# A change to a kernel

A Trainium2 kernel in Tile for eight cores. Each change is traced through the code before it is run; then its result is given, and at the end why.

## The kernel

This version passes the check below.

~~~python
import numpy as np
import ml_dtypes
import concourse.bass as bass
import concourse.replica_groups as rg
from concourse import mybir
from concourse.libnrt import PhysicalAddress
F32 = mybir.dt.float32
BF = mybir.dt.bfloat16
I32 = mybir.dt.int32
ENG = mybir.EngineType
ACTF = mybir.ActivationFunctionType
ALU = mybir.AluOpType
NE = 16
def input_shard_spec():
    return {"L0_attn_x": (("core_a", "core_b", "hbm"), None, None)}
def _consts():
    p = np.arange(128)
    tok = (2 * p[None] + np.arange(2)[:, None]).reshape(-1).astype(np.float32)
    ident = np.eye(128, dtype=np.float32)
    src = (p // 16) * 16 + (p % 16 + 8) % 16
    perm = np.zeros((128, 128), np.float32)
    perm[src, p] = 1.0
    c1 = np.concatenate([ident, perm], axis=1)
    inv = 1.0 / (10000.0 ** (np.arange(0, 16, 2, dtype=np.float32) / np.float32(16)))
    ang = inv[p % 8][:, None].astype(np.float32) * tok[None]
    sgn = np.where(p % 16 < 8, -1.0, 1.0)[:, None]
    mA = (p % 32 < 16).astype(np.float32)[:, None]
    c2 = np.concatenate([np.cos(ang), np.sin(ang) * sgn, mA, 1 - mA], axis=1)
    e2 = np.zeros((128, 128), np.float32)
    e2[2] = 1.0
    e3 = np.zeros((128, 128), np.float32)
    e3[3] = 1.0
    ones = np.zeros((128, 64), np.float32)
    ones[:, 0:16] = 1.0
    ones[:, 48:64] = 1.0
    tri = (p[:, None] < p[None, :]).astype(np.float32)
    iot = np.broadcast_to(np.repeat(np.arange(64, dtype=np.float32) - 128.0, NE)[None], (128, 64 * NE))
    c3 = np.concatenate([e2, e3, ones, tri, np.ones((128, 128), np.float32)], axis=1)
    return [c.astype(ml_dtypes.bfloat16) for c in (c1, c2, c3, iot)]
def _phys(arm, k=0):
    logical0 = arm.logical - arm.logical % 8
    return rg.logical_to_physical_core_id(logical0 + k, arm.node_id_4)
def kernel(tc, ins, outs):
    nc = tc.nc
    out = outs[0]
    V, A, G, T = nc.vector, nc.scalar, nc.gpsimd, nc.tensor
    cds = [nc.inline_tensor(c, name=f"cd{i}") for i, c in enumerate(_consts())]
    x = ins["L0_attn_x"]
    xr = x[:, :, :].flatten_outer_dims().rearrange("(b p n) d -> p b n d", p=128, n=2)
    with tc.sbuf_pool(name="w", bufs=1) as w, tc.sbuf_pool(name="s", bufs=2) as s, \
         tc.psum_pool(name="pO", bufs=1) as pO, tc.psum_pool(name="pm", bufs=3) as pm:
        every = w.tile([128, 8, 2, 2, 256], BF, name="every")
        xt = w.tile([128, 4, 256], BF, name="xt")
        c1 = w.tile([128, 256], BF, name="c1")
        c2 = w.tile([128, 514], BF, name="c2")
        c3 = w.tile([128, 576], BF, name="c3")
        c4 = w.tile([128, 64, NE], BF, name="c4")
        wn = w.tile([128, 4, 2, 256], BF, name="wn")
        R = w.tile([128, 256], BF, name="R")
        gn = w.tile([16, 256], BF, name="gn")
        guw = w.tile([128, 2, NE, 256], BF, name="guw")
        dnw = w.tile([128, NE, 256], BF, name="dnw")
        gh = w.tile([128, 2, 256], BF, name="gh")
        vp = w.tile([128, 4, 8, 2, 32], BF, name="vp")
        wrm = w.tile([128, 256], BF, name="wrm")
        nhalf = w.tile([128, 2], F32, name="nhalf")
        xT = w.tile([128, 2, 512], BF, name="xT")
        WT = w.tile([128, 2, 2, 2, 2, 128], BF, name="WT")
        WT2 = w.tile([128, 2, 2, 256], BF, name="WT2")
        mk = w.tile([128, 2], F32, name="mk")
        bT = w.tile([128, 2, 4], F32, name="bT")
        bTb = w.tile([128, 2, 4], BF, name="bTb")
        brot = w.tile([128, 2, 4], F32, name="brot")
        qks = [w.tile([128, 2, 2, 256], BF, name=f"qk{b}") for b in range(2)]
        qms = [w.tile([128, 2, 2, 256], BF, name=f"qm{b}") for b in range(2)]
        Ps = [[w.tile([128, 2, 4, 512], BF, name=f"P{b}{c}") for c in range(2)] for b in range(2)]
        aTs = [w.tile([128, 2, 256], BF, name=f"aT{b}") for b in range(2)]
        rds = w.tile([128, 2, 2, 256], F32, name="rds")
        GT = w.tile([128, 2, 32], BF, name="GT")
        GWT = w.tile([128, 2, 32], BF, name="GWT")
        x1b = w.tile([128, 4, 256], BF, name="x1b")
        OH = w.tile([128, 4, 64, NE], BF, name="OH")
        OHW = w.tile([128, 4, 64, NE], BF, name="OHW")
        cw = w.tile([128, 4, NE], BF, name="cw")
        msk = w.tile([128, 4, NE], BF, name="msk")
        rstds = w.tile([128, 4], F32, name="rstds")
        eps = 1e-5
        ident = c1[:, 0:128]
        perm = c1[:, 128:256]
        cos = c2[:, 0:256]
        sin = c2[:, 256:512]
        E2 = c3[:, 0:128]
        E3 = c3[:, 128:256]
        on = c3[:, 256:320]
        tri = c3[:, 320:448]
        ones = c3[:, 448:576]
        def bank(tag):
            if tag == "O":
                return pO.tile([128, 512], F32, name="O")
            return pm.tile([128, 512], F32, name="ps")
        def loads():
            V.memset(R[:], 0.0)
            V.memset(wrm[:], 0.0)
            V.memset(gh[:], 0.0)
            V.memset(vp[:], 0.0)
            V.memset(nhalf[:], -0.5)
            def wload(eng, i, nme):
                eng.dma_start(out=wn[:, i], in_=ins[f"L0_attn_{nme}_w"][:, :].rearrange("(c p) d -> p c d", p=128))
            def xload(eng, b):
                eng.dma_start(out=xt[:, 2 * b:2 * b + 2].rearrange("p n d -> p (n d)"), in_=xr[:, b].rearrange("p n d -> p (n d)"))
            S_ = nc.sync
            S_.dma_start(out=c1[:], in_=cds[0][:, :])
            xload(S_, 0)
            wload(S_, 1, "k")
            wload(S_, 0, "q")
            S_.dma_start(out=c2[:], in_=cds[1][:, :])
            G.dma_start(out=gn[:], in_=ins["L0_ffn_gate_w"][:, :])
            for i, nme in enumerate(("q", "k", "v", "out")):
                G.dma_start(out=R[i:i + 1, :], in_=ins[f"L0_attn_{nme}_b"][:].rearrange("(o d) -> o d", o=1))
            wload(S_, 2, "v")
            S_.dma_start(out=c3[:], in_=cds[2][:, :])
            xload(S_, 1)
            wload(S_, 3, "out")
            S_.dma_start(out=c4[:].rearrange("p s e -> p (s e)"), in_=cds[3][:, :])
            for hc in range(2):
                S_.dma_start(out=guw[:, hc], in_=ins["L0_ffn_gate_up_proj"][:, hc * 128:(hc + 1) * 128, :].rearrange("e p f -> p e f"))
            S_.dma_start(out=dnw[:], in_=ins["L0_ffn_down_proj"][:, :, :].rearrange("e p f -> p e f"))
        def warm():
            A.preload_act_table_set("natural_log_exp_and_others")
            fill(bank("O"), 15)
        def fill(ps, n):
            for _ in range(n):
                T.matmul(ps[:, 0:256], wrm[:, 0:128], wrm[:], start=True, stop=True)
        def xtrans(b, eng, tag):
            ps = bank(tag)
            for ic in range(2):
                for n in range(2):
                    T.matmul(ps[:, ic * 256 + n * 128:ic * 256 + (n + 1) * 128], xt[:, 2 * b + n, ic * 128:(ic + 1) * 128], ident, start=True, stop=True)
            eng(xT[:, :, b * 256:(b + 1) * 256], ps[:].rearrange("p (a t) -> p a t", a=2))
        def wtrans(c, e0, e1):
            ps = pS.tile([128, 2, 512], F32, name="S")
            for ic in range(2):
                for m in (1, 0):
                    T.matmul(ps[:, ic, m * 256:(m + 1) * 256], wn[:, m, c, ic * 128:(ic + 1) * 128], c1[:], start=True, stop=True)
            e0(WT[:, c, 0].rearrange("p m r o -> p (m r o)"), ps[:, 0])
            e1(WT[:, c, 1].rearrange("p m r o -> p (m r o)"), ps[:, 1])
        def biases():
            V.tensor_copy(mk[:], c2[:, 512:514])
            ps = bank("ps")
            for c in range(2):
                T.matmul(ps[:, c * 4:c * 4 + 4], R[:, c * 128:(c + 1) * 128], ident[:, 0:4], start=True, stop=True)
            V.tensor_copy(bTb[:].rearrange("p a b -> p (a b)"), ps[:, 0:8])
            V.tensor_copy(bT[:].rearrange("p a b -> p (a b)"), ps[:, 0:8])
            T.matmul(ps[:, 16:24], perm, bTb[:].rearrange("p a b -> p (a b)"), start=True, stop=True)
            V.tensor_copy(brot[:].rearrange("p a b -> p (a b)"), ps[:, 16:24])
        def qkmm(b, c):
            out_ = []
            for m in (1, 0):
                ps = bank("ps")
                for rot in range(2):
                    for ic in range(2):
                        T.matmul(ps[:, rot * 256:(rot + 1) * 256], WT[:, c, ic, m, rot], xT[:, ic, b * 256:(b + 1) * 256], start=ic == 0, stop=ic == 1)
                out_.append(ps)
            return out_
        def rope(b, c, pss, early=False):
            qk, qm = qks[b], qms[b]
            for m, ps in zip((1, 0), pss):
                t1 = s.tile([128, 256], BF, name="t1")
                t2 = s.tile([128, 256], BF, name="t2")
                if early and m == 0:
                    u1 = s.tile([128, 256], BF, name="u1")
                    u2 = s.tile([128, 256], BF, name="u2")
                    A.activation(u1[:], ps[:, 0:256], ACTF.Identity, bias=bT[:, c, m:m + 1])
                    A.activation(u2[:], ps[:, 256:512], ACTF.Identity, bias=brot[:, c, m:m + 1])
                    V.tensor_tensor(t1[:], u1[:], cos, op=ALU.mult)
                    V.tensor_tensor(t2[:], u2[:], sin, op=ALU.mult)
                else:
                    V.scalar_tensor_tensor(t1[:], ps[:, 0:256], bT[:, c, m:m + 1], cos, op0=ALU.add, op1=ALU.mult)
                    V.scalar_tensor_tensor(t2[:], ps[:, 256:512], brot[:, c, m:m + 1], sin, op0=ALU.add, op1=ALU.mult)
                V.tensor_tensor(qk[:, m, c], t1[:], t2[:], op=ALU.add)
            for h in range(2):
                V.tensor_scalar(qm[:, c, h], qk[:, 0, c], mk[:, h:h + 1], None, op0=ALU.mult)
        def score(b, c, k):
            kc, jj = k // 2, k % 2
            qk, qm, P = qks[b], qms[b], Ps[b][c]
            S = pS.tile([128, 2, 512], F32, name="S")
            for j2 in range(2):
                j = jj * 2 + j2
                T.matmul(S[:, j2], qk[32 * j:32 * j + 32, 1, c, kc * 128:(kc + 1) * 128],
                         qm[32 * j:32 * j + 32, c].rearrange("p a t -> p (a t)"), start=True, stop=True)
            A.activation(P[:, kc, 2 * jj:2 * jj + 2], S[:], ACTF.Exp, scale=0.25)
        def pv(b, c):
            P = Ps[b][c]
            ps = bank("O")
            for kind in range(2):
                for kc in range(2):
                    for h in range(2):
                        first = (kc == 0 and h == 0)
                        last = (kc == 1 and h == 1)
                        for j in range(4):
                            rhs = P[:, kc, j, h * 256:(h + 1) * 256]
                            lhsT = on[:, h * 32:h * 32 + 32] if kind == 0 else vp[:, 2 * b + kc, 4 * c + j, h]
                            T.matmul(ps[32 * j:32 * j + 32, kind * 256:kind * 256 + 256], lhsT, rhs, start=first, stop=last)
            return ps
        def norm_a(b, c, ps):
            A.activation(rds[:, b, c], ps[:, 0:256], ACTF.Ln)
            A.activation(rds[:, b, c], rds[:, b, c], ACTF.Exp, scale=-1.0)
        def norm_v(b, c, ps):
            V.tensor_tensor(aTs[b][:, c], ps[:, 256:512], rds[:, b, c], op=ALU.mult)
        def wtrans2(m, tag, eng):
            ps = bank(tag)
            for ic in range(2):
                for oc in range(2):
                    T.matmul(ps[:, ic * 256 + oc * 128:ic * 256 + (oc + 1) * 128], wn[:, 2 + m, oc, ic * 128:(ic + 1) * 128], ident, start=True, stop=True)
            eng(WT2[:, m].rearrange("p a o -> p (a o)"), ps[:])
        def vproj(b, tag):
            ps = bank(tag)
            for n2 in range(2):
                n = 2 * b + n2
                o = ps[:, n2 * 256:n2 * 256 + 256]
                for ic in range(2):
                    T.matmul(o, xT[:, ic, n * 128:(n + 1) * 128], WT2[:, 0, ic], start=ic == 0, stop=False)
                T.matmul(o, E2, R[:], start=False, stop=True)
            psv = ps[:].rearrange("p (n a s d) -> p n a s d", n=2, a=8, s=2)
            for h in range(2):
                V.tensor_copy(vp[:, 2 * b:2 * b + 2, :, h, h * 16:h * 16 + 16], psv[:, :, :, h, :])
        def router_w1():
            gm = w.tile([16, 1], F32, name="gm")
            gc = w.tile([16, 256], F32, name="gc")
            V.tensor_reduce(gm[:], gn[:], axis=mybir.AxisListType.X, op=ALU.add)
            V.tensor_scalar(gm[:], gm[:], -1.0 / 256, None, op0=ALU.mult)
            V.tensor_scalar(gc[:], gn[:], gm[:], None, op0=ALU.add)
            V.tensor_copy(gh[0:16, 0], gc[:])
            V.tensor_tensor(gh[0:16, 1], gc[:], gh[0:16, 0], op=ALU.subtract)
        def router_w2():
            ps = bank("ps")
            for ic in range(2):
                for hl in range(2):
                    T.matmul(ps[:, ic * 32 + hl * 16:ic * 32 + hl * 16 + 16], gh[:, hl, ic * 128:(ic + 1) * 128], ident[:, 0:16], start=True, stop=True)
            V.tensor_copy(GT[:].rearrange("p a b -> p (a b)"), ps[:, 0:64])
        def router_w3():
            ps = bank("ps")
            for c in range(2):
                for oc in range(2):
                    T.matmul(ps[:, c * 32:c * 32 + 32], wn[:, 3, oc, c * 128:(c + 1) * 128], GT[:, oc], start=oc == 0, stop=oc == 1)
            gwf = w.tile([128, 2, 16], F32, name="gwf")
            gwh = w.tile([128, 2, 32], F32, name="gwh")
            V.tensor_copy(gwh[:].rearrange("p a b -> p (a b)"), ps[:, 0:64])
            V.tensor_tensor(gwf[:], gwh[:, :, 0:16], gwh[:, :, 16:32], op=ALU.add)
            V.tensor_copy(GWT[:, :, 0:16], gwf[:])
            V.tensor_tensor(GWT[:, :, 16:32], gwf[:], GWT[:, :, 0:16], op=ALU.subtract)
        def rsqrt(y, var, k):
            ve = s.tile([128, k], F32, name=f"ve{k}")
            V.tensor_scalar(ve[:], var, eps, None, op0=ALU.add)
            G.tensor_tensor(y, ve[:], nhalf[:, 0:k], op=ALU.pow)
        def proj(b, nb):
            aT = aTs[b]
            n0 = 2 * b
            pp, pr = nb(), nb()
            for q in range(2):
                ts = slice(q * 128, q * 128 + 128)
                o = pp[:, q * 256:q * 256 + 256]
                T.matmul(o, ident, xt[:, n0 + q], start=True, stop=False)
                T.matmul(o, E3, R[:], start=False, stop=False)
                for c in range(2):
                    T.matmul(o, aT[:, c, ts], WT2[:, 1, c], start=False, stop=c == 1)
            for q in range(2):
                n = n0 + q
                ts = slice(q * 128, q * 128 + 128)
                o = pr[:, q * 32:q * 32 + 32]
                for ic in range(2):
                    T.matmul(o, xT[:, ic, n * 128:(n + 1) * 128], GT[:, ic], start=ic == 0, stop=False)
                    T.matmul(o, bTb[:, ic, 3:4].to_broadcast([128, 128]), GT[:, ic], start=False, stop=False)
                for c in range(2):
                    T.matmul(o, aT[:, c, ts], GWT[:, c], start=False, stop=c == 1)
            return pp, pr
        def ln_router(b, pp, pr, late):
            n0 = 2 * b
            st = s.tile([128, 2, 6], F32, name="st2")
            mv = s.tile([128, 2, 2], F32, name="mv2")
            lh = s.tile([128, 2, 16], F32, name="lh")
            L = s.tile([128, 2, 24], F32, name="L")
            th = s.tile([128, 2, 24], F32, name="th")
            dn = s.tile([128, 2], F32, name="dn")
            nm = s.tile([128, 2], F32, name="nm")
            cm = s.tile([128, 2, 16], F32, name="cm")
            posm = s.tile([128, 2, 16], BF, name="posm")
            rstd = rstds[:, n0:n0 + 2]
            prl = pr[:, 0:64].rearrange("p (q e) -> p q e", q=2)
            for q in range(2):
                V.bn_stats(st[:, q], pp[:, q * 256:q * 256 + 256])
            for q in range(2):
                V.bn_aggr(mv[:, q], st[:, q])
            rsqrt(rstd, mv[:, :, 1], 2)
            V.tensor_copy(lh[:], prl[:, :, 0:16])
            V.tensor_tensor(L[:, :, 0:16], lh[:], prl[:, :, 16:32], op=ALU.add)
            for q in range(2):
                V.max(L[:, q, 16:24], L[:, q, 0:16])
            V.tensor_tensor(msk[:, n0:n0 + 2], L[:, :, 0:16], L[:, :, 17:18].to_broadcast([128, 2, 16]), op=ALU.is_ge)
            po = pr[:, 256:288]
            T.matmul(po[:, 0:16], tri, msk[:, n0], start=True, stop=True)
            T.matmul(po[:, 16:32], ones, msk[:, n0], start=True, stop=False)
            T.matmul(po[:, 16:32], tri, msk[:, n0 + 1], start=False, stop=True)
            V.scalar_tensor_tensor(nm[:], mv[:, :, 0], -1.0, rstd, op0=ALU.mult, op1=ALU.mult)
            V.tensor_scalar(x1b[:, n0], pp[:, 0:256], mv[:, 0, 0:1], rstd[:, 0:1], op0=ALU.subtract, op1=ALU.mult)
            if late:
                A.activation(x1b[:, n0 + 1], pp[:, 256:512], ACTF.Identity, scale=rstd[:, 1:2], bias=nm[:, 1:2])
            else:
                V.tensor_scalar(x1b[:, n0 + 1], pp[:, 256:512], mv[:, 1, 0:1], rstd[:, 1:2], op0=ALU.subtract, op1=ALU.mult)
            V.scalar_tensor_tensor(posm[:], msk[:, n0:n0 + 2], -128.0, po.rearrange("p (q e) -> p q e", q=2), op0=ALU.mult, op1=ALU.add)
            for q in range(2):
                V.tensor_tensor(OH[:, n0 + q], c4[:], posm[:, q].rearrange("p (o e) -> p o e", o=1).to_broadcast([128, 64, 16]), op=ALU.is_equal)
            return L, th, dn, cm, rstd
        def combine_w(b, r, tanh):
            L, th, dn, cm, rstd = r
            n0 = 2 * b
            V.tensor_tensor(L[:], L[:], rstd.rearrange("p (q o) -> p q o", o=1).to_broadcast([128, 2, 24]), op=ALU.mult)
            if tanh:
                A.activation(th[:], L[:], ACTF.Tanh, scale=0.5)
                V.tensor_scalar(th[:], th[:], 1.0, None, op0=ALU.add)
            else:
                A.activation(th[:], L[:], ACTF.Exp, scale=-1.0)
                V.tensor_scalar(th[:], th[:], 1.0, None, op0=ALU.add)
                V.reciprocal(th[:, :, 0:18], th[:, :, 0:18])
            V.tensor_tensor(dn[:], th[:, :, 16], th[:, :, 17], op=ALU.add)
            V.tensor_tensor(cm[:], th[:, :, 0:16], msk[:, n0:n0 + 2], op=ALU.mult)
            V.reciprocal(dn[:], dn[:])
            V.tensor_tensor(cw[:, n0:n0 + 2], cm[:], dn[:].rearrange("p (q o) -> p q o", o=1).to_broadcast([128, 2, 16]), op=ALU.mult)
        def ohw(b, q):
            n = 2 * b + q
            G.tensor_tensor(OHW[:, n], OH[:, n], cw[:, n].rearrange("p (o e) -> p o e", o=1).to_broadcast([128, 64, 16]), op=ALU.mult)
        yss = [w.tile([128, 8, 256], BF, name=f"ys{b}") for b in range(2)]
        oTs = [w.tile([128, 8, 256], BF, name=f"oT{b}") for b in range(2)]
        def gather(b, g, nb):
            n0 = 2 * b
            xg = s.tile([128, 2, 512], BF, name="xg")
            for hc, k in ((0, V.tensor_copy), (1, A.copy)):
                ps = nb()
                for n in range(2):
                    T.matmul(ps[:], x1b[:, n0 + n, hc * 128:(hc + 1) * 128], OH[:, n0 + n, :, 8 * g:8 * g + 8].rearrange("p s e -> p e s"), start=n == 0, stop=n == 1)
                k(xg[:, hc], ps[:])
            return xg
        def gu(b, g, xg, nb):
            pg, pu = nb(), nb()
            for f, ps in ((0, pg), (1, pu)):
                for e in range(8):
                    for hc in range(2):
                        T.matmul(ps[:, e * 64:(e + 1) * 64], guw[:, hc, 8 * g + e, f * 128:(f + 1) * 128], xg[:, hc, e * 64:(e + 1) * 64], start=hc == 0, stop=hc == 1)
            return pg, pu
        def act(pgu):
            ea = s.tile([128, 512], BF, name="ea")
            it = s.tile([128, 512], BF, name="it")
            A.activation(ea[:], pgu[0][:], ACTF.Silu)
            V.tensor_tensor(it[:], ea[:], pgu[1][:], op=ALU.mult)
            return it
        def down(b, g, it, nb):
            for pr, kk in ((0, A.copy), (1, V.tensor_copy)):
                ps = nb()
                for k in range(2):
                    for h in range(2):
                        e = pr * 4 + k * 2 + h
                        T.matmul(ps[h * 64:h * 64 + 64, k * 256:k * 256 + 256], it[:, e * 64:(e + 1) * 64], dnw[:, 8 * g + e], start=True, stop=True)
                kk(yss[b][:, g * 4 + pr * 2:g * 4 + pr * 2 + 2].rearrange("p a d -> p (a d)"), ps[:])
        def ohT(b, g, nb, k):
            n0 = 2 * b
            pb = nb()[:].bitcast(BF)
            for pr in range(4):
                for q in range(2):
                    for h in range(2):
                        e = 8 * g + 2 * pr + h
                        T.transpose(pb[h * 64:h * 64 + 64, pr * 256 + q * 128:pr * 256 + (q + 1) * 128], OHW[:, n0 + q, :, e], ident)
            k(oTs[b][:, 4 * g:4 * g + 4].rearrange("p a d -> p (a d)"), pb)
        def comb(b, q, nb):
            n = 2 * b + q
            z = nb()
            T.matmul(z[:, 0:256], ident, x1b[:, n], start=True, stop=False)
            for pr in range(8):
                T.matmul(z[:, 0:256], oTs[b][:, pr, q * 128:(q + 1) * 128], yss[b][:, pr], start=False, stop=pr == 7)
            return z
        def ln2(b, q, z):
            st = s.tile([128, 6], F32, name="st")
            mv = s.tile([128, 2], F32, name="mv")
            rstd = s.tile([128, 1], F32, name="rstd")
            V.bn_stats(st[:], z[:, 0:256])
            V.bn_aggr(mv[:], st[:])
            rsqrt(rstd[:], mv[:, 1:2], 1)
            V.tensor_scalar(every[:, 0, b, q], z[:, 0:256], mv[:, 0:1], rstd[:], op0=ALU.subtract, op1=ALU.mult)
        def send(k, b, q0, q1):
            for arm in tc.SwitchCoreId([ENG.Pool], n=128):
                r = arm.logical % 8
                phys, me = _phys(arm), _phys(arm, r)
                pa = PhysicalAddress.from_phys(phys, node_id=arm.node_id_4)
                if r != 0:
                    cc.remote_dma(every[:, r, b, q0:q1], every[:, 0, b, q0:q1], remote_sem=sems[k], pid=pa.pnc, routing_id=pa.rid,
                                  dma_engine_mask=rg.get_dma_mask_from_physical(me, phys))
                else:
                    cc.wait_entry_barrier(synchronizes=[every[:]])
                    n = sum(bin(rg.get_dma_mask_from_physical(_phys(arm, i), phys)).count("1") for i in range(1, 8))
                    cc.wait_inc(sems[k], n, acquire=[every[:, 1:8, b, q0:q1]])
        loads()
        with tc.collective(replica_groups=[list(range(8))], shared_outs=[every[:]], sems=3) as cc, \
             tc.manual_schedule(engines={ENG.PE, ENG.Activation, ENG.DVE, ENG.Pool}):
            sems = cc.sems
            CV, CA = V.tensor_copy, A.copy
            pmb = lambda: bank("ps")
            with tc.psum_pool(name="pS", bufs=2) as pS:
                warm()
                xtrans(0, CA, "ps")
                router_w1()
                wtrans(0, CA, CV)
                biases()
                p = qkmm(0, 0)
                rope(0, 0, p, True)
                wtrans(1, CA, CA)
                p = qkmm(0, 1)
                score(0, 0, 0)
                score(0, 0, 1)
                rope(0, 1, p, True)
                wtrans2(0, "ps", CV)
                score(0, 0, 2)
                xtrans(1, CV, "ps")
                score(0, 0, 3)
                vproj(0, "ps")
                score(0, 1, 0)
                p = qkmm(1, 0)
                score(0, 1, 1)
                od = pv(0, 0)
                rope(1, 0, p)
                score(0, 1, 2)
                norm_a(0, 0, od)
                norm_v(0, 0, od)
                score(0, 1, 3)
                vproj(1, "ps")
                wtrans2(1, "ps", CV)
                score(1, 0, 0)
                p = qkmm(1, 1)
                score(1, 0, 1)
                od = pv(0, 1)
                rope(1, 1, p)
                score(1, 0, 2)
                norm_a(0, 1, od)
                norm_v(0, 1, od)
                score(1, 0, 3)
                router_w2()
                router_w3()
                score(1, 1, 0)
                pp, pr = proj(0, pmb)
                score(1, 1, 1)
                od = pv(1, 0)
                score(1, 1, 2)
                norm_a(1, 0, od)
                norm_v(1, 0, od)
                r0 = ln_router(0, pp, pr, False)
                score(1, 1, 3)
                combine_w(0, r0, False)
                ohw(0, 0)
            od = pv(1, 1)
            norm_a(1, 1, od)
            A.preload_act_table_set("silu_and_others")
            with tc.psum_pool(name="pN", bufs=4, reuse_waits="tile") as pN:
                pnb = lambda: pN.tile([128, 512], F32, name="pn")
                xg0 = gather(0, 0, pmb)
                norm_v(1, 1, od)
                pp, pr = proj(1, pnb)
                p0 = gu(0, 0, xg0, pmb)
                ohw(0, 1)
                xg1 = gather(0, 1, pnb)
                r1 = ln_router(1, pp, pr, True)
                i0 = act(p0)
                p1 = gu(0, 1, xg1, pnb)
                down(0, 0, i0, pmb)
                combine_w(1, r1, True)
                ohw(1, 0)
                i1 = act(p1)
                ohw(1, 1)
                xg2 = gather(1, 0, pnb)
                down(0, 1, i1, pmb)
                p2 = gu(1, 0, xg2, pnb)
                xg3 = gather(1, 1, pnb)
                ohT(0, 0, pmb, CV)
                ohT(0, 1, pmb, CA)
                i2 = act(p2)
                p3 = gu(1, 1, xg3, pnb)
                down(1, 0, i2, pmb)
                i3 = act(p3)
                z0 = comb(0, 0, pnb)
                z1 = comb(0, 1, pnb)
                ohT(1, 0, pmb, CV)
                down(1, 1, i3, pmb)
                ohT(1, 1, pnb, CA)
                ln2(0, 0, z0)
                ln2(0, 1, z1)
                z0 = comb(1, 0, pnb)
                z1 = comb(1, 1, pnb)
                ln2(1, 0, z0)
                ln2(1, 1, z1)
                send(0, 0, 0, 2)
                send(1, 1, 0, 1)
                send(2, 1, 1, 2)
            pid = nc.sync.partition_id()
            outr = out[:, :, :].flatten_outer_dims().rearrange("(r b p n) d -> p r b n d", p=128, b=2, n=2)
            with tc.If(pid == 0):
                nc.sync.dma_start(out=outr[:, :, 0].rearrange("p r n d -> p r (n d)"), in_=every[:, :, 0].rearrange("p r n d -> p r (n d)"))
                for n in range(2):
                    nc.sync.dma_start(out=outr[:, :, 1, n], in_=every[:, :, 1, n])
~~~

## The check

Each version is built for the chip and then run in the instruction-level simulator with its race detector on. The run must end, and the outputs must be finite and agree with the reference within bounds. A version can fail by a data race, a semaphore race, a deadlock, NaN or inf, wrong values, a read of memory that it has not written, or a refusal by the build. The simulator fills memory that was never written with NaN and refuses most reads of bytes that still belong to an earlier tile. Tile gives a tile its slot at its first write; tiles of one tag take their slots in the order in which the code first writes them, while other ready work may be reordered; a deadlock over slots is found when the kernel is built.

## Change 1, to the kernel above

~~~diff
--- before.py
+++ after.py
@@ -26,17 +26,17 @@
     sgn = np.where(p % 16 < 8, -1.0, 1.0)[:, None]
     mA = (p % 32 < 16).astype(np.float32)[:, None]
     c2 = np.concatenate([np.cos(ang), np.sin(ang) * sgn, mA, 1 - mA], axis=1)
-    e2 = np.zeros((128, 128), np.float32)
-    e2[2] = 1.0
-    e3 = np.zeros((128, 128), np.float32)
-    e3[3] = 1.0
+    rows = np.zeros((128, 4, 128), np.float32)
+    for r in range(4):
+        rows[r, r] = 1.0
     ones = np.zeros((128, 64), np.float32)
     ones[:, 0:16] = 1.0
     ones[:, 48:64] = 1.0
     tri = (p[:, None] < p[None, :]).astype(np.float32)
     iot = np.broadcast_to(np.repeat(np.arange(64, dtype=np.float32) - 128.0, NE)[None], (128, 64 * NE))
-    c3 = np.concatenate([e2, e3, ones, tri, np.ones((128, 128), np.float32)], axis=1)
-    return [c.astype(ml_dtypes.bfloat16) for c in (c1, c2, c3, iot)]
+    c3 = np.concatenate([ones, tri, np.ones((128, 128), np.float32)], axis=1)
+    c0 = np.concatenate([rows.reshape(128, 512)], axis=1)
+    return [c.astype(ml_dtypes.bfloat16) for c in (c1, c2, c3, iot, c0)]
 def _phys(arm, k=0):
     logical0 = arm.logical - arm.logical % 8
     return rg.logical_to_physical_core_id(logical0 + k, arm.node_id_4)
@@ -49,11 +49,12 @@
     xr = x[:, :, :].flatten_outer_dims().rearrange("(b p n) d -> p b n d", p=128, n=2)
     with tc.sbuf_pool(name="w", bufs=1) as w, tc.sbuf_pool(name="s", bufs=2) as s, \
          tc.psum_pool(name="pO", bufs=1) as pO, tc.psum_pool(name="pm", bufs=3) as pm:
-        every = w.tile([128, 8, 2, 2, 256], BF, name="every")
+        ev = [w.tile([128, 8, 2, 256], BF, name="ev0"), w.tile([128, 8, 256], BF, name="ev1"), w.tile([128, 8, 256], BF, name="ev2")]
         xt = w.tile([128, 4, 256], BF, name="xt")
         c1 = w.tile([128, 256], BF, name="c1")
+        c0 = w.tile([128, 4, 128], BF, name="c0")
         c2 = w.tile([128, 514], BF, name="c2")
-        c3 = w.tile([128, 576], BF, name="c3")
+        c3 = w.tile([128, 320], BF, name="c3")
         c4 = w.tile([128, 64, NE], BF, name="c4")
         wn = w.tile([128, 4, 2, 256], BF, name="wn")
         R = w.tile([128, 256], BF, name="R")
@@ -68,11 +69,10 @@
         WT = w.tile([128, 2, 2, 2, 2, 128], BF, name="WT")
         WT2 = w.tile([128, 2, 2, 256], BF, name="WT2")
         mk = w.tile([128, 2], F32, name="mk")
-        bT = w.tile([128, 2, 4], F32, name="bT")
         bTb = w.tile([128, 2, 4], BF, name="bTb")
-        brot = w.tile([128, 2, 4], F32, name="brot")
-        qks = [w.tile([128, 2, 2, 256], BF, name=f"qk{b}") for b in range(2)]
-        qms = [w.tile([128, 2, 2, 256], BF, name=f"qm{b}") for b in range(2)]
+        Rr = w.tile([128, 256], BF, name="Rr")
+        qks = [[w.tile([128, 2, 256], BF, name=f"qk{b}{c}") for c in range(2)] for b in range(2)]
+        qms = [[w.tile([128, 2, 256], BF, name=f"qm{b}{c}") for c in range(2)] for b in range(2)]
         Ps = [[w.tile([128, 2, 4, 512], BF, name=f"P{b}{c}") for c in range(2)] for b in range(2)]
         aTs = [w.tile([128, 2, 256], BF, name=f"aT{b}") for b in range(2)]
         rds = w.tile([128, 2, 2, 256], F32, name="rds")
@@ -89,15 +89,17 @@
         perm = c1[:, 128:256]
         cos = c2[:, 0:256]
         sin = c2[:, 256:512]
-        E2 = c3[:, 0:128]
-        E3 = c3[:, 128:256]
-        on = c3[:, 256:320]
-        tri = c3[:, 320:448]
-        ones = c3[:, 448:576]
+        on = c3[:, 0:64]
+        tri = c3[:, 64:192]
+        ones = c3[:, 192:320]
+        E = [c0[:, r] for r in range(4)]
+        def both(t):
+            return t.rearrange("p (o t) -> p o t", o=1).to_broadcast([128, 2, 256])
         def bank(tag):
             if tag == "O":
                 return pO.tile([128, 512], F32, name="O")
             return pm.tile([128, 512], F32, name="ps")
+        act_t = []
         def loads():
             V.memset(R[:], 0.0)
             V.memset(wrm[:], 0.0)
@@ -109,24 +111,29 @@
             def xload(eng, b):
                 eng.dma_start(out=xt[:, 2 * b:2 * b + 2].rearrange("p n d -> p (n d)"), in_=xr[:, b].rearrange("p n d -> p (n d)"))
             S_ = nc.sync
+            def bload(eng, i, nme):
+                eng.dma_start(out=R[i:i + 1, :], in_=ins[f"L0_attn_{nme}_b"][:].rearrange("(o d) -> o d", o=1))
             S_.dma_start(out=c1[:], in_=cds[0][:, :])
             xload(S_, 0)
             wload(S_, 1, "k")
             wload(S_, 0, "q")
+            bload(S_, 1, "k")
+            bload(S_, 0, "q")
+            S_.dma_start(out=c0[:].rearrange("p a b -> p (a b)"), in_=cds[4][:, :])
             S_.dma_start(out=c2[:], in_=cds[1][:, :])
             G.dma_start(out=gn[:], in_=ins["L0_ffn_gate_w"][:, :])
-            for i, nme in enumerate(("q", "k", "v", "out")):
-                G.dma_start(out=R[i:i + 1, :], in_=ins[f"L0_attn_{nme}_b"][:].rearrange("(o d) -> o d", o=1))
+            bload(G, 2, "v")
+            bload(G, 3, "out")
+            xload(S_, 1)
             wload(S_, 2, "v")
             S_.dma_start(out=c3[:], in_=cds[2][:, :])
-            xload(S_, 1)
             wload(S_, 3, "out")
             S_.dma_start(out=c4[:].rearrange("p s e -> p (s e)"), in_=cds[3][:, :])
             for hc in range(2):
                 S_.dma_start(out=guw[:, hc], in_=ins["L0_ffn_gate_up_proj"][:, hc * 128:(hc + 1) * 128, :].rearrange("e p f -> p e f"))
             S_.dma_start(out=dnw[:], in_=ins["L0_ffn_down_proj"][:, :, :].rearrange("e p f -> p e f"))
         def warm():
-            A.preload_act_table_set("natural_log_exp_and_others")
+            act_t.append(A.preload_act_table_set("natural_log_exp_and_others"))
             fill(bank("O"), 15)
         def fill(ps, n):
             for _ in range(n):
@@ -138,56 +145,58 @@
                     T.matmul(ps[:, ic * 256 + n * 128:ic * 256 + (n + 1) * 128], xt[:, 2 * b + n, ic * 128:(ic + 1) * 128], ident, start=True, stop=True)
             eng(xT[:, :, b * 256:(b + 1) * 256], ps[:].rearrange("p (a t) -> p a t", a=2))
         def wtrans(c, e0, e1):
-            ps = pS.tile([128, 2, 512], F32, name="S")
+            ps = sb()
             for ic in range(2):
                 for m in (1, 0):
-                    T.matmul(ps[:, ic, m * 256:(m + 1) * 256], wn[:, m, c, ic * 128:(ic + 1) * 128], c1[:], start=True, stop=True)
-            e0(WT[:, c, 0].rearrange("p m r o -> p (m r o)"), ps[:, 0])
-            e1(WT[:, c, 1].rearrange("p m r o -> p (m r o)"), ps[:, 1])
+                    T.matmul(ps[ic][:, m * 256:(m + 1) * 256], wn[:, m, c, ic * 128:(ic + 1) * 128], c1[:], start=True, stop=True)
+            e0(WT[:, c, 0].rearrange("p m r o -> p (m r o)"), ps[0])
+            e1(WT[:, c, 1].rearrange("p m r o -> p (m r o)"), ps[1])
+        def rswap():
+            V.tensor_copy(mk[:], c2[:, 512:514])
+            rv = R[:].rearrange("p (h a d) -> p h a d", a=2, d=8)
+            rr = Rr[:].rearrange("p (h a d) -> p h a d", a=2, d=8)
+            for a in range(2):
+                V.tensor_copy(rr[:, :, a], rv[:, :, 1 - a])
         def biases():
-            V.tensor_copy(mk[:], c2[:, 512:514])
             ps = bank("ps")
             for c in range(2):
                 T.matmul(ps[:, c * 4:c * 4 + 4], R[:, c * 128:(c + 1) * 128], ident[:, 0:4], start=True, stop=True)
             V.tensor_copy(bTb[:].rearrange("p a b -> p (a b)"), ps[:, 0:8])
-            V.tensor_copy(bT[:].rearrange("p a b -> p (a b)"), ps[:, 0:8])
-            T.matmul(ps[:, 16:24], perm, bTb[:].rearrange("p a b -> p (a b)"), start=True, stop=True)
-            V.tensor_copy(brot[:].rearrange("p a b -> p (a b)"), ps[:, 16:24])
-        def qkmm(b, c):
+        def qkmm(b, c, nb):
             out_ = []
-            for m in (1, 0):
-                ps = bank("ps")
-                for rot in range(2):
+            for rot in range(2):
+                ps = nb()
+                Rm = Rr if rot else R
+                for m in (1, 0):
+                    o = ps[:, m * 256:(m + 1) * 256]
                     for ic in range(2):
-                        T.matmul(ps[:, rot * 256:(rot + 1) * 256], WT[:, c, ic, m, rot], xT[:, ic, b * 256:(b + 1) * 256], start=ic == 0, stop=ic == 1)
+                        T.matmul(o, WT[:, c, ic, m, rot], xT[:, ic, b * 256:(b + 1) * 256], start=ic == 0, stop=False)
+                    T.matmul(o, Rm[:, c * 128:(c + 1) * 128], E[m].rearrange("p (o t) -> p o t", o=1).to_broadcast([128, 2, 128]), start=False, stop=True)
                 out_.append(ps)
             return out_
         def rope(b, c, pss, early=False):
-            qk, qm = qks[b], qms[b]
-            for m, ps in zip((1, 0), pss):
-                t1 = s.tile([128, 256], BF, name="t1")
-                t2 = s.tile([128, 256], BF, name="t2")
-                if early and m == 0:
-                    u1 = s.tile([128, 256], BF, name="u1")
-                    u2 = s.tile([128, 256], BF, name="u2")
-                    A.activation(u1[:], ps[:, 0:256], ACTF.Identity, bias=bT[:, c, m:m + 1])
-                    A.activation(u2[:], ps[:, 256:512], ACTF.Identity, bias=brot[:, c, m:m + 1])
-                    V.tensor_tensor(t1[:], u1[:], cos, op=ALU.mult)
-                    V.tensor_tensor(t2[:], u2[:], sin, op=ALU.mult)
-                else:
-                    V.scalar_tensor_tensor(t1[:], ps[:, 0:256], bT[:, c, m:m + 1], cos, op0=ALU.add, op1=ALU.mult)
-                    V.scalar_tensor_tensor(t2[:], ps[:, 256:512], brot[:, c, m:m + 1], sin, op0=ALU.add, op1=ALU.mult)
-                V.tensor_tensor(qk[:, m, c], t1[:], t2[:], op=ALU.add)
+            qk, qm = qks[b][c], qms[b][c]
+            t1 = s.tile([128, 2, 256], BF, name="t1")
+            t2 = s.tile([128, 2, 256], BF, name="t2")
+            pv_ = [p_[:].rearrange("p (m t) -> p m t", m=2) for p_ in pss]
+            V.tensor_tensor(t1[:], pv_[0], both(cos), op=ALU.mult)
+            if early:
+                u2 = s.tile([128, 2, 256], BF, name="u2")
+                A.copy(u2[:], pv_[1])
+                V.tensor_tensor(t2[:], u2[:], both(sin), op=ALU.mult)
+            else:
+                V.tensor_tensor(t2[:], pv_[1], both(sin), op=ALU.mult)
+            V.tensor_tensor(qk[:], t1[:], t2[:], op=ALU.add)
             for h in range(2):
-                V.tensor_scalar(qm[:, c, h], qk[:, 0, c], mk[:, h:h + 1], None, op0=ALU.mult)
+                V.tensor_scalar(qm[:, h], qk[:, 0], mk[:, h:h + 1], None, op0=ALU.mult)
         def score(b, c, k):
             kc, jj = k // 2, k % 2
-            qk, qm, P = qks[b], qms[b], Ps[b][c]
+            qk, qm, P = qks[b][c], qms[b][c], Ps[b][c]
             S = pS.tile([128, 2, 512], F32, name="S")
             for j2 in range(2):
                 j = jj * 2 + j2
-                T.matmul(S[:, j2], qk[32 * j:32 * j + 32, 1, c, kc * 128:(kc + 1) * 128],
-                         qm[32 * j:32 * j + 32, c].rearrange("p a t -> p (a t)"), start=True, stop=True)
+                T.matmul(S[:, j2], qk[32 * j:32 * j + 32, 1, kc * 128:(kc + 1) * 128],
+                         qm[32 * j:32 * j + 32].rearrange("p a t -> p (a t)"), start=True, stop=True)
             A.activation(P[:, kc, 2 * jj:2 * jj + 2], S[:], ACTF.Exp, scale=0.25)
         def pv(b, c):
             P = Ps[b][c]
@@ -204,7 +213,7 @@
             return ps
         def norm_a(b, c, ps):
             A.activation(rds[:, b, c], ps[:, 0:256], ACTF.Ln)
-            A.activation(rds[:, b, c], rds[:, b, c], ACTF.Exp, scale=-1.0)
+            return A.activation(rds[:, b, c], rds[:, b, c], ACTF.Exp, scale=-1.0)
         def norm_v(b, c, ps):
             V.tensor_tensor(aTs[b][:, c], ps[:, 256:512], rds[:, b, c], op=ALU.mult)
         def wtrans2(m, tag, eng):
@@ -220,7 +229,7 @@
                 o = ps[:, n2 * 256:n2 * 256 + 256]
                 for ic in range(2):
                     T.matmul(o, xT[:, ic, n * 128:(n + 1) * 128], WT2[:, 0, ic], start=ic == 0, stop=False)
-                T.matmul(o, E2, R[:], start=False, stop=True)
+                T.matmul(o, E[2], R[:], start=False, stop=True)
             psv = ps[:].rearrange("p (n a s d) -> p n a s d", n=2, a=8, s=2)
             for h in range(2):
                 V.tensor_copy(vp[:, 2 * b:2 * b + 2, :, h, h * 16:h * 16 + 16], psv[:, :, :, h, :])
@@ -261,7 +270,7 @@
                 ts = slice(q * 128, q * 128 + 128)
                 o = pp[:, q * 256:q * 256 + 256]
                 T.matmul(o, ident, xt[:, n0 + q], start=True, stop=False)
-                T.matmul(o, E3, R[:], start=False, stop=False)
+                T.matmul(o, E[3], R[:], start=False, stop=False)
                 for c in range(2):
                     T.matmul(o, aT[:, c, ts], WT2[:, 1, c], start=False, stop=c == 1)
             for q in range(2):
@@ -354,7 +363,7 @@
             V.tensor_tensor(it[:], ea[:], pgu[1][:], op=ALU.mult)
             return it
         def down(b, g, it, nb):
-            for pr, kk in ((0, A.copy), (1, V.tensor_copy)):
+            for pr, kk in ((0, A.copy), (1, A.copy if b else V.tensor_copy)):
                 ps = nb()
                 for k in range(2):
                     for h in range(2):
@@ -384,122 +393,133 @@
             V.bn_stats(st[:], z[:, 0:256])
             V.bn_aggr(mv[:], st[:])
             rsqrt(rstd[:], mv[:, 1:2], 1)
-            V.tensor_scalar(every[:, 0, b, q], z[:, 0:256], mv[:, 0:1], rstd[:], op0=ALU.subtract, op1=ALU.mult)
-        def send(k, b, q0, q1):
+            if q == 0:
+                V.tensor_scalar(piece(b, q, 0), z[:, 0:256], mv[:, 0:1], rstd[:], op0=ALU.subtract, op1=ALU.mult)
+            else:
+                nm = s.tile([128, 1], F32, name="nm1")
+                V.scalar_tensor_tensor(nm[:], mv[:, 0:1], -1.0, rstd[:], op0=ALU.mult, op1=ALU.mult)
+                A.activation(piece(b, q, 0), z[:, 0:256], ACTF.Identity, scale=rstd[:], bias=nm[:])
+        def piece(b, q, r):
+            return ev[0][:, r, q] if b == 0 else ev[1 + q][:, r]
+        def send(k):
             for arm in tc.SwitchCoreId([ENG.Pool], n=128):
                 r = arm.logical % 8
                 phys, me = _phys(arm), _phys(arm, r)
                 pa = PhysicalAddress.from_phys(phys, node_id=arm.node_id_4)
                 if r != 0:
-                    cc.remote_dma(every[:, r, b, q0:q1], every[:, 0, b, q0:q1], remote_sem=sems[k], pid=pa.pnc, routing_id=pa.rid,
+                    cc.remote_dma(ev[k][:, r], ev[k][:, 0], remote_sem=sems[k], pid=pa.pnc, routing_id=pa.rid,
                                   dma_engine_mask=rg.get_dma_mask_from_physical(me, phys))
                 else:
-                    cc.wait_entry_barrier(synchronizes=[every[:]])
+                    cc.wait_entry_barrier(synchronizes=[ev[k][:]])
                     n = sum(bin(rg.get_dma_mask_from_physical(_phys(arm, i), phys)).count("1") for i in range(1, 8))
-                    cc.wait_inc(sems[k], n, acquire=[every[:, 1:8, b, q0:q1]])
+                    cc.wait_inc(sems[k], n, acquire=[ev[k][:, 1:8]])
         loads()
-        with tc.collective(replica_groups=[list(range(8))], shared_outs=[every[:]], sems=3) as cc, \
-             tc.manual_schedule(engines={ENG.PE, ENG.Activation, ENG.DVE, ENG.Pool}):
+        with tc.collective(replica_groups=[list(range(8))], shared_outs=[t[:] for t in ev], sems=3) as cc:
             sems = cc.sems
             CV, CA = V.tensor_copy, A.copy
             pmb = lambda: bank("ps")
             with tc.psum_pool(name="pS", bufs=2) as pS:
+                def sb():
+                    t = pS.tile([128, 2, 512], F32, name="S")
+                    return [t[:, 0], t[:, 1]]
                 warm()
                 xtrans(0, CA, "ps")
-                router_w1()
                 wtrans(0, CA, CV)
-                biases()
-                p = qkmm(0, 0)
+                rswap()
+                p = qkmm(0, 0, pmb)
                 rope(0, 0, p, True)
                 wtrans(1, CA, CA)
-                p = qkmm(0, 1)
+                biases()
+                router_w1()
                 score(0, 0, 0)
                 score(0, 0, 1)
-                rope(0, 1, p, True)
+                p = qkmm(0, 1, pmb)
+                score(0, 0, 2)
+                score(0, 0, 3)
+                rope(0, 1, p, False)
+                score(0, 1, 0)
+                score(0, 1, 1)
+                xtrans(1, CA, "ps")
                 wtrans2(0, "ps", CV)
-                score(0, 0, 2)
-                xtrans(1, CV, "ps")
-                score(0, 0, 3)
                 vproj(0, "ps")
-                score(0, 1, 0)
-                p = qkmm(1, 0)
-                score(0, 1, 1)
                 od = pv(0, 0)
+                p = qkmm(1, 0, pmb)
+                score(0, 1, 2)
+                score(0, 1, 3)
                 rope(1, 0, p)
-                score(0, 1, 2)
                 norm_a(0, 0, od)
                 norm_v(0, 0, od)
-                score(0, 1, 3)
+                score(1, 0, 0)
+                score(1, 0, 1)
                 vproj(1, "ps")
-                wtrans2(1, "ps", CV)
-                score(1, 0, 0)
-                p = qkmm(1, 1)
-                score(1, 0, 1)
                 od = pv(0, 1)
+                p = qkmm(1, 1, pmb)
+                score(1, 0, 2)
+                score(1, 0, 3)
                 rope(1, 1, p)
-                score(1, 0, 2)
                 norm_a(0, 1, od)
                 norm_v(0, 1, od)
-                score(1, 0, 3)
+                score(1, 1, 0)
+                score(1, 1, 1)
+                wtrans2(1, "ps", CV)
                 router_w2()
                 router_w3()
-                score(1, 1, 0)
-                pp, pr = proj(0, pmb)
-                score(1, 1, 1)
                 od = pv(1, 0)
                 score(1, 1, 2)
+                score(1, 1, 3)
                 norm_a(1, 0, od)
                 norm_v(1, 0, od)
+                pp, pr = proj(0, pmb)
                 r0 = ln_router(0, pp, pr, False)
-                score(1, 1, 3)
                 combine_w(0, r0, False)
-                ohw(0, 0)
             od = pv(1, 1)
-            norm_a(1, 1, od)
-            A.preload_act_table_set("silu_and_others")
-            with tc.psum_pool(name="pN", bufs=4, reuse_waits="tile") as pN:
+            last = norm_a(1, 1, od)
+            norm_v(1, 1, od)
+            with tc.issue_after(last.ins):
+                pl = A.preload_act_table_set("silu_and_others")
+            with tc.psum_pool(name="pN", bufs=4, reuse_waits="tile") as pN, tc.issue_after(pl.ins):
                 pnb = lambda: pN.tile([128, 512], F32, name="pn")
                 xg0 = gather(0, 0, pmb)
-                norm_v(1, 1, od)
+                p0 = gu(0, 0, xg0, pmb)
+                ohw(0, 0)
                 pp, pr = proj(1, pnb)
-                p0 = gu(0, 0, xg0, pmb)
+                r1 = ln_router(1, pp, pr, True)
                 ohw(0, 1)
-                xg1 = gather(0, 1, pnb)
-                r1 = ln_router(1, pp, pr, True)
                 i0 = act(p0)
-                p1 = gu(0, 1, xg1, pnb)
-                down(0, 0, i0, pmb)
+                xg1 = gather(0, 1, pmb)
+                p1 = gu(0, 1, xg1, pmb)
+                xg2 = gather(1, 0, pnb)
+                p2 = gu(1, 0, xg2, pnb)
                 combine_w(1, r1, True)
                 ohw(1, 0)
+                ohw(1, 1)
+                down(0, 0, i0, pmb)
+                i2 = act(p2)
+                xg3 = gather(1, 1, pnb)
+                p3 = gu(1, 1, xg3, pnb)
                 i1 = act(p1)
-                ohw(1, 1)
-                xg2 = gather(1, 0, pnb)
                 down(0, 1, i1, pmb)
-                p2 = gu(1, 0, xg2, pnb)
-                xg3 = gather(1, 1, pnb)
                 ohT(0, 0, pmb, CV)
                 ohT(0, 1, pmb, CA)
-                i2 = act(p2)
-                p3 = gu(1, 1, xg3, pnb)
-                down(1, 0, i2, pmb)
-                i3 = act(p3)
-                z0 = comb(0, 0, pnb)
-                z1 = comb(0, 1, pnb)
-                ohT(1, 0, pmb, CV)
-                down(1, 1, i3, pmb)
-                ohT(1, 1, pnb, CA)
+                down(1, 0, i2, pnb)
+                z0 = comb(0, 0, pmb)
+                z1 = comb(0, 1, pmb)
                 ln2(0, 0, z0)
                 ln2(0, 1, z1)
+                send(0)
+                i3 = act(p3)
+                ohT(1, 0, pnb, CV)
+                ohT(1, 1, pnb, CA)
+                down(1, 1, i3, pnb)
                 z0 = comb(1, 0, pnb)
                 z1 = comb(1, 1, pnb)
                 ln2(1, 0, z0)
                 ln2(1, 1, z1)
-                send(0, 0, 0, 2)
-                send(1, 1, 0, 1)
-                send(2, 1, 1, 2)
+                send(1)
+                send(2)
             pid = nc.sync.partition_id()
             outr = out[:, :, :].flatten_outer_dims().rearrange("(r b p n) d -> p r b n d", p=128, b=2, n=2)
             with tc.If(pid == 0):
-                nc.sync.dma_start(out=outr[:, :, 0].rearrange("p r n d -> p r (n d)"), in_=every[:, :, 0].rearrange("p r n d -> p r (n d)"))
+                nc.sync.dma_start(out=outr[:, :, 0].rearrange("p r n d -> p r (n d)"), in_=ev[0][:].rearrange("p r n d -> p r (n d)"))
                 for n in range(2):
-                    nc.sync.dma_start(out=outr[:, :, 1, n], in_=every[:, :, 1, n])
+                    nc.sync.dma_start(out=outr[:, :, 1, n], in_=ev[1 + n][:])
~~~

### Trace

1. Hunks in order.
 - `_consts`: `e2`/`e3` leave c3 (now 320 columns); a fifth constant `c0`, 512 columns, is added.
 - Tiles: `every` is split into `ev[0..2]`; `c0` and `Rr` are added; `bT` and `brot` are removed; `qks`/`qms` are now per (b, c).
 - Views: `on`, `tri` and `ones` are re-based; `E[0..3]` and `both` are new.
 - Loads: q and k biases move to the SP queue, `c0` is loaded, and x block 1 moves earlier.
 - `wtrans` goes through `sb()`; `rswap` is new; `biases` is trimmed.
 - `qkmm` adds the bias by matmul with one bank per rot; `rope` covers q and k together.
 - `down` for b=1 uses only `A.copy`; `ln2` with q=1 normalises on Activation.
 - `send` uses one `ev[k]` per semaphore.
 - `manual_schedule` is dropped, `issue_after` is added, and the call order and PSUM tags change.

2. Constants. `rows[r, r] = 1.0` on shape (128, 4, 128) makes partition r of block r all ones. After reshape to 512, `E[2] = c0[:, 2]` equals the old e2, and `E[3]` the old e3. c3 is 64+128+128 = 320, matching the slices 0:64, 64:192 and 192:320. List index 4 is c0, and `cds[4]` loads it into [128, 4, 128] flattened. This agrees.

3. Bias matmul. `T.matmul(o, Rm[:, c * 128:(c + 1) * 128], E[m]...to_broadcast([128, 2, 128])` gives o[j, t] = sum over k of R[k, c*128+j]·E[m][k, t] = R[m, c*128+j]. Row 0 is q and row 1 is k, by `bload(S_, 1, "k")` and `bload(S_, 0, "q")`. The moving operand has 256 columns and o has 256. A 3-D moving operand on a flat output already appears in `gather` (8×64 on 512). The values are right.

4. Is `Rr` the same rotation as `perm`? `perm` takes source (p//16)*16 + (p%16+8)%16. `rswap` views 256 as 16×2×8 and copies half 1-a to half a, the same swap within 16. Both a values run over all 128 partitions, and `V.memset(R[:], 0.0)` covers the rows that no DMA fills. So no NaN enters the K=128 contraction.

5. Could the rows of R be read before the four bias DMAs land? `rswap` and the matmul read tile R, and Tile tracks RAW against the memset and all DMAs, whichever queue carries them. Closed.

6. Do the q/k bias DMAs on SP cast? The Trainium skill's DMA page makes a cast GpSimd-only. The bias dtype is not printed; `wload` on SP already puts the sibling weights into BF tiles, so the weights are not cast. A float32 bias would be refused, but nothing printed gives it a dtype other than the weights'. This stays a small doubt.

7. Accumulation bits in `qkmm`. One bank holds m=1 at columns 256:512, then m=0 at 0:256. m=1 runs ic 0 (start), ic 1, bias (stop) before m=0's start. By the skill's PSUM page that start clears bits over the whole bank, so the m=1 group must be complete by then. Could the free scheduler pull m=0's start ahead while m=1's bias waits on c0? Tile keeps queue order between two TensorE instructions on one bank of a tensor, so the sequence stays. `pv` and `proj` rest on the same edge. Closed.

8. `rope`. Bank rot 0 viewed as (m t) is multiplied by cos repeated over m; rot 1 by sin. Each instruction has one PSUM input and one SBUF input. `u2` is [128, 2, 256], a full bank. `qk[:, 1, ...]` is k and `qk[:, 0]` is q, as `score` reads them. t1, t2 and u2 are wholly written. `mk` is written in `rswap` before the first `rope`. No reader of `bT` or `brot` remains.

9. `wtrans` through `sb()`: ps[0] and ps[1] are separate banks of one S tile; the copies write all of `WT[:, c, ic]`. `sb` is defined before the first `wtrans` call. Banks: pO 1, pm 3, pS 2×2 = 8; later pO 1, pm 3, pN 4 = 8. SBUF: c0 +1024, c3 -512, Rr +512, bT/brot -64, t1/t2 +2048, u1 gone -1024, u2 +1024, nm1 small; about 3 KB growth on roughly 150 KB. Fits.

10. pm slots (3), first phase: xtrans 1; qkmm(0,0) 2, freed by `rope`; biases takes the third; qkmm(0,1) takes freed ones; single tiles with immediate copies follow; qkmm(1,0) 2; vproj 1; qkmm(1,1) 2; then wtrans2, w2, w3; `proj(0)` holds 2 until `ln_router(0)`. Each holder's release needs nothing first-written later under the same tag. pO (1): each `pv` waits for the previous `norm_a`/`norm_v`, which come earlier. pS: the wtrans tiles precede the scores.

11. pm, second phase: gather(0,0) 2, each copied out; p0 2; gather(0,1) needs two in turn through the one free slot, each freed by its copy; p1 then takes that slot and needs p0 freed by `act(p0)`, which depends only on p0. No cycle.

12. pN (4): pp, pr freed by `ln_router(1)`; gather(1,0) 2; p2 2; gather(1,1) 2; p3 2. At worst p2 and p3 fill four, and `act(p2)` frees p2 for down(1,0). `act(p3)` frees the rest before ohT(1,·), down(1,1), z0 and z1.

13. SBUF tags with two slots: `ea`/`it` are written i0, i2, i1, i3. i1 needs i0 or i2 released, and down(0,0) frees i0; i3 needs one more released, and either down(0,1) frees i1 or down(1,0) frees i2, which has pN slots as above. `xg` goes xg0, xg1, xg2, xg3, each third waiting on an earlier `gu`. No cycle.

14. `issue_after`. `last` is the Exp of norm_a(1,1), which depends on pv(1,1) only; nothing before it needs an Activation result from the pN block. So the chain last, pl, later Activation work is acyclic. The Exp in `combine_w(0, r0, False)` lies outside both blocks and could land after the silu preload. The skill's ScalarE page says a missing function gives a wrong result, but also that the back end puts a load before every activation that needs one. That costs time rather than correctness.

15. `ln2` q=1: rstd·z - mean·rstd on Activation with [128,1] scale and bias equals the Vector form. Both read z after `bn_stats`; Tile serialises two engines on one bank of a tensor. `piece(1, q, 0)` is `ev[1 + q][:, 0]`.

16. Sends. Core r writes `ev[k][:, r]` on core 0 from its own `ev[k][:, 0]`, with `sems[k]` used once per k. Core 0 waits for n, the mask bits of cores 1..7, and acquires `ev[k][:, 1:8]`. With `send(0)` earlier, core 0's Pool may block before the b=1 rsqrt; does a peer need anything from core 0 after that? Peers only send, and only the entry signal comes from core 0. So no cycle. If the scheduler moved a send, different semaphores and tiles keep the counts apart.

17. Entry barrier: it now names `ev[k]` per send, while `shared_outs` lists all three. No local instruction on core 0 touches slots 1:8 before the acquire. The output DMAs read `ev[0][:]` and `ev[1 + n][:]`, after the slot 0 writes and the acquire; shapes [128, 8, 512] and [128, 8, 256] match the out views.

18. Forecast: no failing line was found. The riskiest new access is the bias accumulation of `qkmm` under free scheduling, closed by the kept TensorE order per bank and by E[m]'s single row of ones. What remains is the bias dtype on SP and the builder's handling of the sends without a manual schedule. A pass is expected.

Verdict before the run: it passes the check (chance of passing: 77 in 100).

### Result

The version passed the check.

## Why change 1 passed

A near version read memory that it had not written, or went out of bounds:

~~~text
concourse.bass_interp.WorkerFailure: Worker process crashed during simulation: 1 (exit code 1), 2 (exit code 1), 3 (exit code 1), 4 (exit code 1), 5 (exit code 1), 6 (exit code 1), 7 (exit code 1), 8 (exit code 1)
Worker 1 raised RuntimeError: Attempt to read data for sbuf tensor mk_127 (id: 27) accessed memory that's uninitialized
(The other workers' errors are in this exception's `raised`, and on stderr.)
~~~

From that version to this one:

~~~diff
--- before.py
+++ after.py
@@ -153,4 +153,5 @@
             e1(WT[:, c, 1].rearrange("p m r o -> p (m r o)"), ps[1])
         def rswap():
+            V.tensor_copy(mk[:], c2[:, 512:514])
             rv = R[:].rearrange("p (h a d) -> p h a d", a=2, d=8)
             rr = Rr[:].rearrange("p (h a d) -> p h a d", a=2, d=8)
@@ -158,5 +159,4 @@
                 V.tensor_copy(rr[:, :, a], rv[:, :, 1 - a])
         def biases():
-            V.tensor_copy(mk[:], c2[:, 512:514])
             ps = bank("ps")
             for c in range(2):
~~~

The easiest place to break was the move from `bT`/`brot` to a bias matmul, which pushed `biases()` later. In the new order `rope(0, 0, p, True)` runs before `biases()`, and `rope` reads `mk[:, h:h + 1]` as the per-partition scalar of `V.tensor_scalar(qm[:, h], qk[:, 0], ...)`.

In the near version `V.tensor_copy(mk[:], c2[:, 512:514])` still stood in `biases()`. At the first `rope` no instruction had written `mk`, so Tile had no write to order that read behind. The simulator's message names exactly that tile: "sbuf tensor mk_127" was uninitialized.

The passing version puts the copy first in `rswap()`, which the code calls before `qkmm(0, 0, pmb)` and the first `rope`. Tile tracks the read after the write from then on, and the copy itself waits for the c2 load.

The rule comes from the message and the tracing order of the code: dependencies are drawn only to accesses already traced. The other tile `biases()` writes, `bTb`, is first read in `proj(0, pmb)`, far later, so leaving that part behind is safe. `Rr` is fully written in the same `rswap()`.

On a chip. No chip run of this version is shown, and a pass in the simulator leaves that open.

The trace in hindsight. The forecast was right. Step 8 decided it: `mk` "is written in `rswap` before the first `rope`", the very line the near version lacked; step 4 closed `Rr`.

Step 16's "core 0's Pool may block" does not hold for `cc.wait_inc` itself: it has no `block_collective=True`, so it executes nothing and holds no engine; later accesses to the `acquire=` buffers wait. The step's conclusion, no cycle, stands.

Step 8 is too wide at "Each instruction has one PSUM input and one SBUF input": in the early branch the sin product reads `u2` and `sin`, both in SBUF, and the `qk` sum reads `t1` and `t2`. No instruction of `rope` takes two PSUM inputs, so nothing turned on it.

Step 18 ranked the `qkmm` accumulation as riskiest, while the near run failed on `mk`. Step 6 rested on an unprinted dtype; the pass settles for the build that the q and k bias loads on SP are accepted. The pass also settles the doubt over sends without `manual_schedule`, in the simulator only.

To carry over. When a setup function is moved later because part of its output is no longer needed early, list every tile it writes and check that each first reader still comes after that write in the order the code issues it.
